# A change to a kernel

A Trainium2 kernel in Tile. Each change is traced through the code before it is run; then its result is given, and at the end why.

## The inputs

The reference program's inputs, by name, type and shape:

~~~text
x: float32 [32, 128, 32, 32]
L0_conv_weight: float32 [128, 128, 3, 3]
L0_conv_bias: float32 [128]
L1_conv_nin_w: float32 [128, 128]
L1_conv_bn1_g: float32 [128]
L1_conv_bn1_b: float32 [128]
L1_conv_bn1_m: float32 [128]
L1_conv_bn1_v: float32 [128]
L1_conv_in_proj_w: float32 [512, 128]
L1_conv_conv_w: float32 [256, 4]
L1_conv_conv_b: float32 [256]
L1_conv_x_proj_w: float32 [40, 256]
L1_conv_dt_proj_w: float32 [256, 8]
L1_conv_dt_proj_b: float32 [256]
L1_conv_A_log: float32 [256, 16]
L1_conv_D: float32 [256]
L1_conv_out_proj_w: float32 [128, 256]
L1_conv_nin2_w: float32 [128, 128]
L1_conv_bn2_g: float32 [128]
L1_conv_bn2_b: float32 [128]
L1_conv_bn2_m: float32 [128]
L1_conv_bn2_v: float32 [128]
L2_conv_conv1_w: float32 [8, 128]
L2_conv_conv1_b: float32 [8]
L2_conv_bn_g: float32 [8]
L2_conv_bn_b: float32 [8]
L2_conv_bn_m: float32 [8]
L2_conv_bn_v: float32 [8]
L2_conv_convh_w: float32 [128, 8]
L2_conv_convh_b: float32 [128]
L2_conv_convw_w: float32 [128, 8]
L2_conv_convw_b: float32 [128]
L2_conv_mlpx_w1: float32 [128, 128]
L2_conv_mlpx_b1: float32 [128]
L2_conv_mlpx_w2: float32 [128, 128]
L2_conv_mlpx_b2: float32 [128]
L2_conv_mlpy_w1: float32 [128, 128]
L2_conv_mlpy_b1: float32 [128]
L2_conv_mlpy_w2: float32 [128, 128]
L2_conv_mlpy_b2: float32 [128]
L2_conv_adjust_w: float32 [128, 256]
L2_conv_mx_in_w: float32 [512, 128]
L2_conv_mx_conv_w: float32 [256, 1, 4]
L2_conv_mx_conv_b: float32 [256]
L2_conv_mx_xproj_w: float32 [40, 256]
L2_conv_mx_dt_w: float32 [256, 8]
L2_conv_mx_dt_b: float32 [256]
L2_conv_mx_Alog: float32 [256, 16]
L2_conv_mx_D: float32 [256]
L2_conv_mx_out_w: float32 [128, 256]
L2_conv_my_in_w: float32 [512, 128]
L2_conv_my_conv_w: float32 [256, 1, 4]
L2_conv_my_conv_b: float32 [256]
L2_conv_my_xproj_w: float32 [40, 256]
L2_conv_my_dt_w: float32 [256, 8]
L2_conv_my_dt_b: float32 [256]
L2_conv_my_Alog: float32 [256, 16]
L2_conv_my_D: float32 [256]
L2_conv_my_out_w: float32 [128, 256]
L3_conv_pre_w: float32 [4, 128]
L3_conv_pre_b: float32 [4]
L3_conv_q_weights: float32 [2, 4, 3]
L3_conv_post_w: float32 [128, 4]
L3_conv_post_b: float32 [128]
~~~

## The kernel

This version passes the check below. Parts that the changes do not touch are left out, as marked.

~~~python
import math
from contextlib import ExitStack
import ml_dtypes
import numpy as np
import concourse.bacc as bacc
import concourse.bass as bass
import concourse.tile as tile
from concourse import mybir
from concourse.bass_utils import run_bass_kernel_spmd
F32 = mybir.dt.float32
BF16 = mybir.dt.bfloat16
AF = mybir.ActivationFunctionType
# ... lines 13 to 15 left out
P = 128
S = 32
HW = S * S
L = S + 3
DS = 16
DTR = 8
NQ = 4
# ... lines 23 to 34 left out
def constants():
    group = np.kron(np.eye(P // 4), np.full((4, 4), 0.25))
    ident = np.eye(P)
    combos = [(1, a, b, c) for a in (1, -1) for b in (1, -1) for c in (1, -1)]
    turns = np.zeros((NQ, 16))
    offset = np.zeros((16, 1))
# ... lines 41 to 44 left out
        offset[t] = 0.25 * (t // 8)
# ... lines 46 to 86 left out
def layout(i):
# ... lines 88 to 90 left out
    out = {
# ... lines 92 to 98 left out
        "nin": np.stack([g("L1_conv_nin_w").T, g("L1_conv_nin2_w").T], axis=1),
        "c1": g("L2_conv_conv1_w").T,
        "chw": np.stack([g("L2_conv_convh_w").T, g("L2_conv_convw_w").T], axis=1),
        "mlp": np.stack(
            [g(f"L2_conv_mlp{a}_w{j}").T for a in "xy" for j in (1, 2)], axis=1
        ),
        "adj": halves(g("L2_conv_adjust_w").T),
# ... lines 106 to 108 left out
        "post": g("L3_conv_post_w").T,
# ... lines 110 to 112 left out
    for name, args, flips in (
        ("m1", [g("L1_conv_" + k) for k in keys1], (False, True)),
        ("mx", [g("L2_conv_mx_" + k) for k in keys2], (False,)),
        ("my", [g("L2_conv_my_" + k) for k in keys2], (False,)),
    ):
        for k, v in mamba_arrays(*args, flips).items():
            out[f"{name}_{k}"] = v
    return {k: np.ascontiguousarray(v) for k, v in out.items()}
def back(ap):
# ... lines 122 to 128 stand in the diff
        return self.pool.tile(shape, dtype, tag=tag, name=name, bufs=self.BUFS.get(tag, 1))
class Mamba:
    def __init__(self, k, pool, name, variants):
        nc, d = k.nc, k.d
        self.zw = pool.tile([P, variants, 2 * P], F32, name=f"{name}_zw")
        self.xw = pool.tile([P, 2, P], F32, name=f"{name}_xw")
        self.dw = pool.tile([P, 2 * P], F32, name=f"{name}_dw")
        self.ow = pool.tile([P, variants, 2, P], F32, name=f"{name}_ow")
        self.pv = pool.tile([P, 2, 3 + DS], F32, name=f"{name}_pv")
        self.wc = pool.tile([P, variants, 4, 2 * P], F32, name=f"{name}_wc")
        self.na = pool.tile([P, 2, DS], F32, name=f"{name}_na")
# ... lines 140 to 146 stand in the diff
            nc.sync.dma_start(cw, d[f"{name}_cw"][:, t].to_broadcast([P, 2 * P]))
            for v in range(variants):
                nc.vector.tensor_tensor(self.wc[:, v, t], uw[:, v], cw, ALU.mult)
        nc.scalar.activation(self.na, self.pv[:, :, 3:], AF.Exp)
        nc.vector.tensor_scalar(self.na, self.na, -1.0, None, ALU.mult)
        for h in range(2):
            nc.vector.tensor_scalar(self.skip[:, h], k.ident, self.vec(2, h), None, ALU.mult)
    def vec(self, which, h):
        return self.pv[:, h, which : which + 1]
class Stage:
    def __init__(self, run, *, pe=0.0, act=0.0, pool=0.0, dve=0.0, takes=False, gap=1, at=0):
# ... lines 158 to 164 stand in the diff
        self.ch = min(512, T)
        self.chunks = [slice(c, c + self.ch) for c in range(0, T, self.ch)]
    def stages(self, at=0):
        k, m, v, T, ch = self.k, self.m, self.v, self.T, self.ch
        nc = k.nc
        n = len(self.chunks)
        blocks = [(h, c) for h in range(2) for c in range(n)]
        def new(tag, dtype=F32, halves=True):
            return k.work.tile([P, 2, T] if halves else [P, T], dtype, tag=tag, name=tag)
        def project(h, c, part):
            def run():
                if (h, c, part) == (0, 0, 0):
                    self.uc = new("uc")
                if part == 0:
                    self.ps = k.mm(ch)
                    k.open += 1
                ps = self.ps
                for j in (2 * part, 2 * part + 1):
                    nc.tensor.matmul(
                        self.view(ps), m.wc[:, v, j, h * P : (h + 1) * P], self.taps(j, c),
                        start=(j == 0), stop=(j == 3),
                    )
# ... lines 187 to 195 stand in the diff
        def small(c):
            def run():
                cs = self.chunks[c]
                ps = k.mm(ch)
                if c == 0:
                    self.dbl = new("dbl", halves=False)
                for h in range(2):
                    nc.tensor.matmul(ps, m.xw[:, h], self.uc[:, h, cs], start=(h == 0), stop=(h == 1))
                k.later(lambda: nc.scalar.copy(self.dbl[:, cs], ps))
            return run
# ... lines 206 to 211 stand in the diff
            self.w = new("sp_w")
            self.rest = self.w[:, 0]
        def split1():
            nc.gpsimd.tensor_tensor(self.rest[64:], self.dbl[64:], self.parts[64:], ALU.subtract)
        def split2():
            nc.gpsimd.tensor_copy(self.parts[64:], self.rest[64:])
        def split3():
            nc.gpsimd.tensor_tensor(self.rest[96:], self.rest[96:], self.parts[96:], ALU.subtract)
        def split4():
            nc.gpsimd.tensor_copy(self.parts[96:], self.rest[96:])
        def rate(h):
            def run():
                if h == 0:
                    self.dt, self.du, self.r = new("dt"), new("du"), new("sp_r")
                for c, cs in enumerate(self.chunks):
                    at = 32 * (2 * h + c)
                    ps = k.mm(ch)
                    nc.tensor.matmul(
                        ps, m.dw[at : at + 32, h * P : (h + 1) * P], self.dbl[at : at + 32, cs],
                        start=True, stop=True,
                    )
                    k.later(parted(h, cs, ps))
            return run
        def parted(h, cs, ps):
            def run():
                nc.scalar.activation(self.du[:, h, cs], ps, AF.Abs, bias=m.vec(1, h))
# ... lines 238 to 245 stand in the diff
                w = self.w[:, h]
                nc.scalar.activation(w, self.du[:, h], AF.Identity, bias=k.one)
                nc.scalar.activation(w, w, AF.Identity, bias=k.less)
            return run
        def total(what, h):
            out, a, b, op = {
                "lost": ("w", "w", "du", ALU.subtract), "rest": ("r", "r", "w", ALU.subtract),
                "dt": ("dt", "dt", "r", ALU.add), "du": ("du", "dt", "uc", ALU.mult),
            }[what]
            def run():
                o, a_, b_ = (getattr(self, t)[:, h] for t in (out, a, b))
                nc.gpsimd.tensor_tensor(o, a_, b_, op)
            return run
        def totals(what):
            return [Stage(total(what, h), pool=2.3) for h in range(2)]
        taken = [
            Stage(project(h, c, part), pe=1.75, act=0.7 + 2.6 * part * c, takes=part == 0, at=at - 14)
            for h, c in blocks for part in range(2)
# ... lines 264 to 275 stand in the diff
        nc = k.nc
        def gate(h, c):
            def run():
                if h == 0 and c == 0:
                    self.sz = k.work.tile([P, 2, T], F32, tag="sz", name="sz")
                cs = self.chunks[c]
                ps = k.mm(self.ch)
                nc.tensor.matmul(
                    self.view(ps), m.zw[:, self.v, h * P : (h + 1) * P], self.here(c),
# ... lines 285 to 291 stand in the diff
        return [
            Stage(gate(h, c), pe=0.9, act=0.6 + 2.6 * c, takes=True)
            for h in range(2) for c in range(len(self.chunks))
        ]
class Plan:
    RATES = (1.3, 1.9, 1.2, 0.6)
    def __init__(self, k):
        self.k, self.streams = k, []
        self.credit = list(self.RATES)
    def add(self, stages, start, end):
        if stages:
            self.streams.append({"left": list(stages), "last": start - 1, "start": start, "end": end})
    def slot(self, i):
        k = self.k
        self.credit = [min(c + r, 2.0 * r) for c, r in zip(self.credit, self.RATES)]
        def slack(s):
            return (s["end"] - i) / len(s["left"])
        for s in sorted((s for s in self.streams if s["start"] <= i), key=slack):
            stage = s["left"][0]
            if i < max(stage.at, s["last"] + stage.gap):
                continue
            if stage.takes and k.open > 1:
# ... lines 314 to 316 left out
            stage.run()
            self.credit = [c_ - c for c, c_ in zip(stage.cost, self.credit)]
            s["last"] = i
            s["left"].pop(0)
        late = [s for s in self.streams if s["left"] and s["end"] < i]
        assert not late, (i, [(s["start"], s["end"], len(s["left"])) for s in late])
        self.streams = [s for s in self.streams if s["left"]]
    def alone(self):
        k, i = self.k, 10**6
        while self.streams:
            for s in list(self.streams):
                if not k.sticky:
                    k.flush()
                s["left"].pop(0).run()
                if not s["left"]:
                    self.streams.remove(s)
            if not k.sticky:
                k.flush()
# ... lines 335 to 343 stand in the diff
        self.steps = steps
        for i in range(3):
            self.load(i)
        self.decay(0)
        self.decay(1)
        self.spread(0)
        self.input(0)
        for i in range(len(steps)):
            self.decay(i + 2)
            if not k.sticky:
                k.flush()
            self.spread(i + 1)
# ... lines 356 to 366 stand in the diff
        if not self.has(i):
            return
        k, (w, h, n) = self.k, self.steps[i]
        self.cc[i] = t = k.work.tile([P, w.T], F32, tag="cc", name="cc")
        k.nc.sync.dma_start(t, w.rows[n : n + 1].to_broadcast([P, w.T]))
    def decay(self, i):
        if not self.has(i):
# ... lines 374 to 379 stand in the diff
    def spread(self, i):
        if not self.has(i):
# ... lines 382 to 391 stand in the diff
        k.nc.vector.tensor_tensor(t, w.du[:, h], t, ALU.mult)
    def scan(self, i):
        k, (w, h, n) = self.k, self.steps[i]
        way = back if w.reverse else (lambda ap: ap)
        self.hh[i] = t = k.work.tile([P, w.T], F32, tag="hh", name="hh")
        k.nc.vector.tensor_tensor_scan(
            way(t), way(self.da.pop(i)), way(self.bu.pop(i)), 0.0, ALU.mult, ALU.add
        )
    def weigh(self, i):
        k, (w, h, n) = self.k, self.steps[i]
        t = self.hh[i]
        k.nc.gpsimd.tensor_tensor(t, t, self.cc.pop(i), ALU.mult)
    def add(self, i):
        if not self.has(i):
            return
        k, (w, h, n) = self.k, self.steps[i]
        nc, m = k.nc, w.m
        t = self.hh.pop(i)
        if n == 0:
            self.y = []
            for c, cs in enumerate(w.chunks):
                y = k.psy.tile([P, w.ch], F32, tag=f"y{c}", name=f"y{c}")
                self.y.append(y)
                nc.tensor.matmul(y, m.skip[:, h], w.uc[:, h, cs], start=True, stop=False)
                if not w.first:
                    nc.tensor.matmul(y, k.ident, self.carry[:, h, cs], start=False, stop=False)
        for y, cs in zip(self.y, w.chunks):
            nc.tensor.matmul(y, k.ident, t[:, cs], start=False, stop=(n == DS - 1))
        if n < DS - 1:
            return
        if not w.last:
            if h == 0:
                self.carry = k.work.tile([P, 2, w.T], F32, tag="carry", name="carry")
# ... lines 425 to 443 stand in the diff
    def flush(self):
        found, self.waiting, self.sticky = self.waiting, [], False
        for read in found:
            read()
    def group_stats(self, xt, pool, mv=None):
        nc = self.nc
        st = pool.tile([P, 2, 6], F32, tag="gn_st", name="gn_st")
        for j in range(2):
            nc.vector.bn_stats(st[:, j], xt[:, j * 512 : (j + 1) * 512])
        ag = pool.tile([P, 2], F32, tag="gn_ag", name="gn_ag")
        nc.vector.bn_aggr(ag, st.rearrange("p a b -> p (a b)"))
        if mv is None:
            mv = pool.tile([P, 2], F32, tag="gn_mv", name="gn_mv")
        ps = self.mm()
# ... lines 458 to 461 left out
        nc.vector.scalar_tensor_tensor(dv, dv, dv, ag[:, 1:2], ALU.mult, ALU.add)
        ps = self.mm()
        nc.tensor.matmul(ps[:, 0:1], self.group, dv, start=True, stop=True)
        nc.scalar.activation(dv, ps[:, 0:1], AF.Sqrt, bias=self.eps)
# ... lines 466 to 473 left out
        nc.scalar.activation(sc, v, AF.Sqrt, bias=self.eps[:rows])
# ... lines 475 to 483 left out
    def stats_stages(self, xt, pool, mv):
        nc = self.nc
        t = {}
        def sums():
            st = pool.tile([P, 2, 6], F32, tag="gn_st", name="gn_st")
# ... lines 489 to 494 left out
            nc.tensor.matmul(t["ps"][:, 0:1], self.group, t["ag"][:, 0:1], start=True, stop=True)
            self.later(spread)
        def spread():
            nc.vector.tensor_copy(mv()[:, 0:1], t["ps"][:, 0:1])
# ... lines 499 to 504 left out
            nc.tensor.matmul(t["ps"][:, 0:1], self.group, t["dv"], start=True, stop=True)
            self.later(deviation)
        def deviation():
            nc.vector.tensor_scalar(t["dv"], t["ps"][:, 0:1], 1e-5, None, ALU.add)
            nc.gpsimd.tensor_tensor(mv()[:, 1:2], t["dv"], self.power, ALU.pow)
        return [
            Stage(sums, dve=1.6), Stage(mean, pe=0.3, takes=True, gap=2),
            Stage(variance, pe=0.3, takes=True, gap=3),
        ]
    def run(self):
        tc, nc, d = self.tc, self.nc, self.d
        with ExitStack() as ctx:
            cst = ctx.enter_context(tc.tile_pool(name="cst", bufs=1))
            self.dram = ctx.enter_context(tc.tile_pool(name="dram", bufs=2, space=bass.MemoryType.DRAM))
            cbig = cst.tile([P, 2 * P], F32, name="cbig")
            nc.sync.dma_start(cbig, d["cbig"])
            self.group, self.ident = cbig[:, :P], cbig[:, P:]
            self.sel = cst.tile([P, DS, P], BF16, name="sel")
            nc.sync.dma_start(self.sel, d["sel"])
            self.vecs = cst.tile([P, len(VEC)], F32, name="vecs")
            nc.scalar.dma_start(self.vecs, d["vec"])
            self.eps = cst.tile([P, 1], F32, name="eps")
            nc.vector.memset(self.eps, 1e-5)
            self.one = cst.tile([P, 1], F32, name="one")
            nc.vector.memset(self.one, 1.0)
            self.less = cst.tile([P, 1], F32, name="less")
# ... lines 531 to 537 stand in the diff
                self.psm = scans.enter_context(tc.tile_pool(name="psm", bufs=2, space=PSUM))
                self.psb = scans.enter_context(tc.tile_pool(name="psb", bufs=2, space=PSUM))
# ... lines 540 to 545 stand in the diff
    def vec(self, name):
        i = VI[name]
        return self.vecs[:, i : i + 1]
    def images(self):
        tc, nc, d = self.tc, self.nc, self.d
        with ExitStack() as ctx:
            par = ctx.enter_context(tc.tile_pool(name="par", bufs=1))
            img = ctx.enter_context(tc.tile_pool(name="img", bufs=2))
# ... lines 554 to 558 left out
            bn = [
                self.fold_bn(par, f"bn{j}", *(self.vec(f"L1_conv_bn{j}_{c}") for c in "gbmv"), P)
# ... lines 561 to 570 left out
            def layer0(im):
                hpad = im.hpad
                def load():
                    im.xt = img.tile([P, HW], F32, tag="xt", name="xt")
# ... lines 575 to 577 left out
                    im.mv = img.tile([P, 2], F32, tag="gn_mv", name="gn_mv")
# ... lines 579 to 587 left out
                def conv(c, row):
                    def run():
                        if row == 0:
                            im.ps = self.mm()
                            self.open += 1
                        for jj in range(3):
                            nc.tensor.matmul(
                                im.ps.rearrange("p (h w) -> p h w", w=S), w0[:, 3 * row + jj],
                                xpad[:, 16 * c + row : 16 * c + row + 16, jj : jj + S],
                                start=(row == 0 and jj == 0), stop=(row == 2 and jj == 2),
                            )
                        if row == 2:
                            self.open -= 1
                            self.later(added(c, im.ps))
# ... lines 602 to 607 left out
                def normal():
                    im.g2 = img.tile([P, HW], F32, tag="tmp", name="g2")
                    normalized(im.g2, im.xt)
                def inner(c):
                    def run():
                        ps = self.mm()
                        nc.tensor.matmul(
                            ps, nin[:, 0], im.g2[:, c * 512 : (c + 1) * 512], start=True, stop=True
                        )
                        self.later(
                            lambda: nc.scalar.activation(
                                hpad[:, 3 + c * 512 : 3 + (c + 1) * 512], ps, AF.Relu,
                                bias=bn[0][1], scale=bn[0][0],
                            )
                        )
                    return run
                stats = self.stats_stages(lambda: im.xt, img, lambda: im.mv)
                return [
                    Stage(load), *stats, Stage(pad, act=1.2, gap=2),
                    *(Stage(conv(c, r), pe=2.6, takes=r == 0) for c in range(2) for r in range(3)),
                    *stats, Stage(normal, act=1.2, gap=2),
                    *(Stage(inner(c), pe=0.9, act=0.8, takes=True) for c in range(2)),
                ]
            def way_out(im, w):
                def run(c):
                    def run():
                        cs = slice(c * 512, (c + 1) * 512)
                        if w.v == 0 and c == 0:
                            im.o = img.tile([P, HW], F32, tag="tmp", name="o")
# ... lines 637 to 643 stand in the diff
                        self.later(
                            lambda: nc.vector.scalar_tensor_tensor(
                                into, ps, 0.25, had, ALU.mult, ALU.add
                            )
                        )
                    return run
                return [Stage(run(c), pe=1.75, dve=0.7, takes=True) for c in range(2)]
            def end(im):
                def inner(c):
                    def run():
                        cs = slice(c * 512, (c + 1) * 512)
                        ps = self.mm()
                        nc.tensor.matmul(ps, nin[:, 1], im.o[:, cs], start=True, stop=True)
                        self.later(
                            lambda: nc.scalar.activation(
                                im.o[:, cs], ps, AF.Relu, bias=bn[1][1], scale=bn[1][0]
                            )
                        )
                    return run
                def total():
                    nc.gpsimd.tensor_tensor(im.xt, im.xt, im.o, ALU.add)
                    nc.sync.dma_start(
                        self.x2[im.idx : im.idx + 1].rearrange("a p l -> p (a l)"), im.xt
                    )
                    im.st = img.tile([P, 2 * L + 2], F32, tag="means", name="st")
                    nc.gpsimd.memset(im.st, 0.0)
                def rows():
                    nc.vector.tensor_reduce(
                        im.st[:, 3:L], im.xt.rearrange("p (h w) -> p h w", w=S), AX.X, ALU.add
                    )
                def columns():
                    nc.vector.tensor_reduce(
                        im.st[:, L + 3 : 2 * L], im.xt.rearrange("p (h w) -> p w h", w=S),
                        AX.X, ALU.add,
                    )
                def means():
                    st, mv = im.st, im.st[:, 2 * L :]
# ... lines 681 to 689 stand in the diff
                    Stage(total, pool=2.4, gap=2), Stage(rows, dve=1.3, gap=2),
                    Stage(columns, dve=1.3), *stats, Stage(means, dve=0.5, gap=2),
                ]
            images, ways, plan = [], [], Plan(self)
            for j in range(self.n):
                im = Image()
                im.idx, im.hpad = j, hpads[j % 2]
                images.append(im)
                for v in range(2):
                    for r in range(2):
                        def taps(t, c, hp=im.hpad, r=r):
                            at = (6 - t if r else t) + c * 512
                            return hp[:, at : at + 512]
                        def here(c, hp=im.hpad):
                            return hp[:, 3 + c * 512 : 3 + (c + 1) * 512]
# ... lines 705 to 730 stand in the diff
                plan.alone()
    def attention(self, right):
        tc, nc, d = self.tc, self.nc, self.d
        T = self.n * S
        ch = min(512, T)
        per = ch // S
        with ExitStack() as ctx:
            par = ctx.enter_context(tc.tile_pool(name="par2", bufs=1))
            ms = [Mamba(self, par, "mx", 1), Mamba(self, par, "my", 1)]
# ... lines 740 to 750 left out
            self.circuit(right, par)
            view = lambda ps: ps.rearrange("p (n l) -> p n l", l=S)
            chunks = [(c, slice(c * ch, (c + 1) * ch)) for c in range(T // ch)]
            biases = [self.vec("L2_conv_convh_b"), self.vec("L2_conv_convw_b")]
            g8s, ways = [], []
            both8 = self.work.tile([8, 2, T], F32, tag="carry", name="g8")
            for a, m in enumerate(ms):
                def taps(t, c, a=a):
# ... lines 759 to 761 left out
                for c, cs in chunks:
                    ps = self.mm(ch)
                    nc.tensor.matmul(view(ps[:8]), c1, taps(3, c), start=True, stop=True)
                    nc.scalar.activation(g8[:, cs], ps[:8], AF.Gelu, bias=sh, scale=sc)
                ways.append(
                    Direction(
                        self, m, 0, taps, lambda c, taps=taps: taps(3, c), view, T, segment=S
                    )
                )
            def maps(a):
                def part(c, cs):
                    def run():
                        ps = self.mm(ch)
                        nc.tensor.matmul(ps, chw[:, a], g8s[a][:, cs], start=True, stop=True)
                        nc.scalar.activation(
                            self.maps[:, c * per : (c + 1) * per, a * S : (a + 1) * S],
                            view(ps), AF.Sigmoid, bias=biases[a],
                        )
                    return run
                return [Stage(part(c, cs), pe=0.9, act=0.7, takes=True) for c, cs in chunks]
            def out(a):
                axis = "xy"[a]
                t = {}
                def gate(c, cs):
                    if c == 0:
                        t[1] = self.work.tile([P, T], F32, tag="dbl", name="t1")
# ... lines 788 to 794 stand in the diff
                        lambda: nc.scalar.activation(t[1][:, cs], ps, AF.Sigmoid, bias=biases[a])
                    )
                def inner(c, cs):
                    if c == 0:
                        t[2] = self.work.tile([P, T], F32, tag="sp_r", name="t2")
                    ps = self.mm(ch)
                    nc.tensor.matmul(ps, mlp[:, 2 * a], t[1][:, cs], start=True, stop=True)
                    self.later(
                        lambda: nc.scalar.activation(
                            t[2][:, cs], ps, AF.Gelu, bias=self.vec(f"L2_conv_mlp{axis}_b1")
                        )
                    )
                def outer(c, cs):
                    ps = self.mm(ch)
                    nc.tensor.matmul(ps, mlp[:, 2 * a + 1], t[2][:, cs], start=True, stop=True)
                    self.later(
                        lambda: nc.scalar.activation(
                            self.maps[:, c * per : (c + 1) * per, (2 + a) * S : (3 + a) * S],
                            view(ps), AF.Identity, bias=self.vec(f"L2_conv_mlp{axis}_b2"),
                        )
                    )
                return [
                    Stage(lambda part=part, c=c, cs=cs: part(c, cs), pe=1.8, act=0.7, takes=True, gap=2 - c)
                    for part in (gate, inner, outer) for c, cs in chunks
                ]
            with tc.manual_schedule():
                each = Steps.SLOTS
                plan = Plan(self)
                ahead = ways[1].stages()
                done = 5 * T // ch
                plan.add(ways[0].stages() + ahead[:done], 0, 0)
                plan.alone()
                for a, w in enumerate(ways):
                    plan.add(w.gates(), a * each + 1, a * each + 14)
                    plan.add(maps(a), a * each + 4, a * each + 28)
                plan.add(ahead[done:], 1, each - 4)
                plan.add(out(0), each + 2, 2 * each - 2)
                Steps(self).run(ways, plan)
                plan.add(out(1), 0, 0)
                plan.alone()
    def sine(self, pool, name, turns, rows, cols):
        nc = self.nc
        k = pool.tile([rows, cols], F32, name=name)
        nc.vector.tensor_scalar(k, turns, MAGIC, None, ALU.add)
        nc.vector.tensor_scalar(k, k, MAGIC, None, ALU.subtract)
        nc.vector.tensor_tensor(turns, turns, k, ALU.subtract)
        nc.scalar.activation(turns, turns, AF.Sin, scale=TWO_PI)
    def circuit(self, keep, pool):
        nc, d = self.nc, self.d
        small = keep.tile([16, 65], F32, name="csmall")
        nc.sync.dma_start(small, d["csmall"])
        signs, offset, start, ez = small[:NQ, 0:16], small[:, 16:17], small[:, 17:33], small[:NQ, 33:65]
# ... lines 847 to 854 left out
        self.wt = keep.tile([P, 16], F32, name="wt")
        ps = self.mm()
# ... lines 857 to 859 left out
        ps = self.mm()
# ... lines 861 to 863 left out
        ps = self.mm()
# ... lines 865 to 875 left out
        sa, sb, st, ca, cb, ct = (ang[:, i] for i in range(6))
        u = pool.tile([16, 6, g], F32, name="u")
        for at, (x, y, neg) in enumerate(
            ((ca, ct, 1), (sa, ct, 1), (sa, ct, -1), (cb, st, 1), (cb, st, -1), (sb, st, 1))
        ):
# ... lines 881 to 891 left out
        for layer in range(2):
            for w in range(NQ):
# ... lines 894 to 898 left out
                for i in range(2):
                    for part in range(2):
                        dst = split(new, part, i)
                        begun = False
                        for j in range(2):
                            re, im, nim = (t[:, gate : gate + 1] for t in mats[i][j])
# ... lines 905 to 928 left out
    def tail(self):
        tc, nc, d = self.tc, self.nc, self.d
        with ExitStack() as ctx:
            par = ctx.enter_context(tc.tile_pool(name="par3", bufs=1))
            img = ctx.enter_context(tc.tile_pool(name="img3", bufs=3))
# ... lines 934 to 1002 left out
~~~

## The check

Each version is built for the chip and then run in the instruction-level simulator with its race detector on. The run must end, and the outputs must be finite and agree with the reference within bounds. A version can fail by a data race, a semaphore race, a deadlock, NaN or inf, wrong values, a read of memory that it has not written, or a refusal by the build. The simulator fills memory that was never written with NaN and refuses most reads of bytes that still belong to an earlier tile. Tile gives a tile its slot at its first write; tiles of one tag take their slots in the order in which the code first writes them, while other ready work may be reordered; a deadlock over slots is found when the kernel is built. The race detector takes semaphore waits and drains, with what follows from them, as order. Queue order serves between TensorE's matmuls and transposes, except in the row-tile case below; on another engine it does not order a compute instruction's write after an earlier compute instruction's read, whatever the distance. It also counts as data races, when nothing orders them, two engines on one PSUM bank and 32-partition quadrant, reads included; two matmuls from different row tiles of one tiling mode into one bank and quadrant; and two Pool instructions in which different Q7 cores both read or both write the same 16 partitions, the cores being counted from each operand's start partition. A wait on an engine's compute instruction covers its earlier compute instructions. Most reads of SBUF or PSUM bytes last written under another tensor's name are refused, padding included.

## Change 1, to the kernel above

~~~diff
--- before.py
+++ after.py
@@ -122,7 +122,9 @@
     step, count = ap.ap[-1]
     return bass.AP(ap.tensor, ap.offset + step * (count - 1), [*ap.ap[:-1], (-step, count)])
 class Work:
-    BUFS = {"uc": 2, "dt": 2, "du": 2, "parts": 2, "cc": 4, "da": 4, "hh": 3}
+    BUFS = {
+        "uc": 2, "dt": 2, "du": 2, "parts": 2, "cc": 3, "da": 4, "hh": 3, "bt": 2, "but": 2,
+    }
     def __init__(self, pool):
         self.pool = pool
     def tile(self, shape, dtype, tag, name):
@@ -140,7 +142,7 @@
         self.skip = pool.tile([P, 2, P], F32, name=f"{name}_skip")
         for key in ("zw", "xw", "dw", "ow", "pv"):
             nc.scalar.dma_start(getattr(self, key), d[f"{name}_{key}"])
-        uw = k.work.tile([P, variants, 2 * P], F32, name=f"{name}_uw", tag="gated")
+        uw = k.work.tile([P, variants, 2 * P], F32, name=f"{name}_uw", tag="sz")
         nc.sync.dma_start(uw, d[f"{name}_uw"])
         for t in range(4):
             cw = k.work.tile([P, 2 * P], F32, name=f"{name}_cw{t}", tag="cc")
@@ -158,7 +160,9 @@
         self.run, self.cost = run, (pe, act, pool, dve)
         self.takes, self.gap, self.at = takes, gap, at
 class Direction:
-    def __init__(self, k, m, v, taps, here, view, T, *, reverse=False, first=True, last=True, segment=None):
+    def __init__(self, k, m, v, taps, here, view, T, *, reverse=False, first=True, last=True, segment=None,
+                 turned=False):
+        self.turned = turned
         self.k, self.m, self.v, self.T = k, m, v, T
         self.taps, self.here, self.view = taps, here, view
         self.reverse, self.first, self.last, self.segment = reverse, first, last, segment
@@ -187,9 +191,7 @@
                 if part == 1:
                     k.open -= 1
                     k.later(
-                        lambda: nc.scalar.activation(
-                            self.uc[:, h, self.chunks[c]], ps, AF.Silu, bias=m.vec(0, h)
-                        ),
+                        lambda: k.silu(self.uc[:, h, self.chunks[c]], ps, bias=m.vec(0, h)),
                         more=c + 1 < n,
                     )
             return run
@@ -206,6 +208,17 @@
         def keep():
             self.rows = k.dram.tile([DS, T], F32, tag="rows", name="rows")
             nc.sync.dma_start(self.rows, self.dbl[:DS])
+        def turn():
+            ps = k.mm()
+            for b in range(T // P):
+                nc.tensor.matmul(
+                    ps[:, 32 * b : 32 * (b + 1)], self.dbl[32:64, b * P : (b + 1) * P],
+                    k.ident[32:64, 32:64], start=True, stop=True, is_transpose=True,
+                )
+            self.bt = k.work.tile([P, T // P, 32], F32, tag="bt", name="bt")
+            k.later(
+                lambda: nc.scalar.copy(self.bt.rearrange("p b n -> p (b n)"), ps[:, : T // 4])
+            )
         def split0():
             self.parts = new("parts", BF16, halves=False)
             nc.gpsimd.tensor_copy(self.parts, self.dbl)
@@ -238,8 +251,10 @@
                 nc.scalar.activation(self.r[:, h, cs], ps, AF.Relu, bias=m.vec(1, h))
             return run
         def expo():
+            k.exps()
             nc.scalar.activation(self.du, self.du, AF.Exp, scale=-1.0)
         def log():
+            k.exps()
             nc.scalar.activation(self.dt, self.du, AF.Ln, bias=k.one)
         def rounded(h):
             def run():
@@ -264,12 +279,34 @@
         ]
         small_ = [Stage(small(c), pe=1.75, act=0.6, takes=True, gap=1 if c else 3) for c in range(n)]
         return [
-            *taken, *small_, Stage(keep, gap=2), Stage(split0, pool=1.1),
+            *taken, *small_, Stage(keep, gap=2),
+            *([Stage(turn, pe=0.9, act=0.5, takes=True)] if self.turned else []),
+            Stage(split0, pool=1.1),
             Stage(rate(0), pe=1.2, act=2.8, takes=True, at=at + 1),
             Stage(split1, pool=2.3), Stage(rate(1), pe=1.2, act=2.8, takes=True),
             Stage(split2, pool=1.1), Stage(expo, act=1.9, gap=2), Stage(split3, pool=2.3),
             Stage(split4, pool=1.1), *(Stage(rounded(h), act=2.2) for h in range(2)),
-            *totals("lost"), Stage(log, act=4.5), *totals("rest"), *totals("dt"), *totals("du"),
+            *totals("lost"), Stage(log, act=1.9), *totals("rest"), *totals("dt"), *totals("du"),
+        ]
+    def turns(self):
+        k = self.k
+        nc, B = k.nc, self.T // P
+        def turn(h, g):
+            def run():
+                if (h, g) == (0, 0):
+                    self.dut = k.work.tile([P, 2, B, P], F32, tag="dut", name="dut")
+                ps = k.mm()
+                for b in range(4):
+                    at = (4 * g + b) * P
+                    nc.tensor.matmul(
+                        ps[:, b * P : (b + 1) * P], self.du[:, h, at : at + P], k.ident,
+                        start=True, stop=True, is_transpose=True,
+                    )
+                into = self.dut[:, h, 4 * g : 4 * g + 4].rearrange("p b d -> p (b d)")
+                k.later(lambda: nc.scalar.copy(into, ps))
+            return run
+        return [
+            Stage(turn(h, g), pe=0.5, act=0.6, takes=True) for h in range(2) for g in range(B // 4)
         ]
     def gates(self):
         k, m, T = self.k, self.m, self.T
@@ -285,7 +322,7 @@
                     start=True, stop=True,
                 )
                 k.later(
-                    lambda: nc.scalar.activation(self.sz[:, h, cs], ps, AF.Silu),
+                    lambda: k.silu(self.sz[:, h, cs], ps),
                     more=c + 1 < len(self.chunks),
                 )
             return run
@@ -335,9 +372,10 @@
         k.flush()
 class Steps:
     SLOTS = 2 * DS
+    TURNED = range(7, 2 * DS, 3)
     def __init__(self, k):
         self.k = k
-        self.cc, self.da, self.hh, self.bu = {}, {}, {}, {}
+        self.cc, self.da, self.hh, self.bu, self.but = {}, {}, {}, {}, {}
     def run(self, ways, plan):
         k = self.k
         steps = [(w, h, n) for w in ways for h in range(2) for n in range(DS)]
@@ -356,11 +394,14 @@
             self.scan(i)
             self.input(i + 1)
             plan.slot(i)
+            self.scale(i + 3)
             self.weigh(i)
             self.add(i - 1)
             self.load(i + 3)
         self.add(len(steps) - 1)
         k.flush()
+    def turned(self, i):
+        return self.steps[i][0].turned and i % self.SLOTS in self.TURNED
     def has(self, i):
         return 0 <= i < len(self.steps)
     def load(self, i):
@@ -374,6 +415,7 @@
             return
         k, (w, h, n) = self.k, self.steps[i]
         self.da[i] = t = k.work.tile([P, w.T], F32, tag="da", name="da")
+        k.exps()
         k.nc.scalar.activation(t, w.dt[:, h], AF.Exp, scale=w.m.na[:, h, n : n + 1])
         if w.segment:
             k.nc.gpsimd.memset(t[:, 0 :: w.segment], 0.0)
@@ -382,10 +424,25 @@
             return
         k, (w, h, n) = self.k, self.steps[i]
         self.bu[i] = t = k.psb.tile([P, w.T], F32, tag="bu", name="bu")
+        if self.turned(i):
+            but = self.but.pop(i)
+            for b in range(w.T // P):
+                k.nc.tensor.matmul(
+                    t[:, b * P : (b + 1) * P], but[:, b], k.ident,
+                    start=True, stop=True, is_transpose=True,
+                )
+            return
         for cs in w.chunks:
             k.nc.tensor.matmul(t[:, cs], k.sel[:, n], w.parts[:, cs], start=True, stop=True)
+    def scale(self, i):
+        if not self.has(i) or not self.turned(i):
+            return
+        k, (w, h, n) = self.k, self.steps[i]
+        self.but[i] = t = k.work.tile([P, w.T // P, P], F32, tag="but", name="but")
+        for b in range(w.T // P):
+            k.nc.scalar.activation(t[:, b], w.dut[:, h, b], AF.Copy, scale=w.bt[:, b, n : n + 1])
     def input(self, i):
-        if not self.has(i):
+        if not self.has(i) or self.turned(i):
             return
         k, (w, h, n) = self.k, self.steps[i]
         t = self.bu[i]
@@ -425,19 +482,25 @@
             for y, cs in zip(self.y, w.chunks):
                 nc.scalar.copy(self.carry[:, h, cs], y)
         else:
-            if h == 0:
-                w.gated = k.work.tile([P, 2, w.T], F32, tag="gated", name="gated")
             for y, cs in zip(self.y, w.chunks):
-                nc.vector.tensor_tensor(w.gated[:, h, cs], y, w.sz[:, h, cs], ALU.mult)
+                nc.vector.tensor_tensor(w.sz[:, h, cs], y, w.sz[:, h, cs], ALU.mult)
 class Kernel:
     def __init__(self, tc, d, out):
         self.tc, self.nc, self.d, self.out = tc, tc.nc, d, out
         self.n = out.shape[0]
         self.waiting, self.open, self.sticky = [], 0, False
+        self.plain = False
     def mm(self, cols=512):
         if len(self.waiting) + self.open > 1:
             self.flush()
         return self.psm.tile([P, cols], F32, tag="mm", name="mm")
+    def silu(self, *args, **kw):
+        self.nc.scalar.activation(*args, AF.Silu, **kw)
+        self.plain = False
+    def exps(self):
+        if not self.plain:
+            self.nc.scalar.preload_act_table_set("natural_log_exp_and_others")
+        self.plain = True
     def later(self, read, more=False):
         self.waiting.append(read)
         self.sticky = more
@@ -531,7 +594,7 @@
             nc.vector.memset(self.less, -1.0)
             self.power = cst.tile([P, 1], F32, name="power")
             nc.vector.memset(self.power, -0.5)
-            self.means = cst.tile([P, self.n, 2 * L + 2], F32, name="means")
+            self.stats = self.dram.tile([P, self.n, 2 * L + 2], F32, name="stats", bufs=1)
             self.x2 = self.dram.tile([self.n, P, HW], F32, name="x2", bufs=1)
             with ExitStack() as scans:
                 self.work = Work(scans.enter_context(tc.tile_pool(name="work", bufs=1)))
@@ -540,6 +603,8 @@
                 self.psy = scans.enter_context(tc.tile_pool(name="psy", bufs=1, space=PSUM))
                 self.images()
                 right = ctx.enter_context(tc.tile_pool(name="maps", bufs=1, side="right"))
+                self.means = right.tile([P, self.n, 2 * L + 2], F32, name="means")
+                nc.sync.dma_start(self.means, self.stats)
                 self.maps = right.tile([P, self.n, 4 * S], F32, name="maps")
                 self.attention(right)
             self.tail()
@@ -637,7 +702,7 @@
                         ps = self.mm()
                         for h in range(2):
                             nc.tensor.matmul(
-                                ps, m.ow[:, w.v, h], w.gated[:, h, cs], start=(h == 0), stop=(h == 1)
+                                ps, m.ow[:, w.v, h], w.sz[:, h, cs], start=(h == 0), stop=(h == 1)
                             )
                         into = im.o[:, cs]
                         had = into if w.v else im.hpad[:, 3 + c * 512 : 3 + (c + 1) * 512]
@@ -681,9 +746,7 @@
                     both = st[:, : 2 * L].rearrange("p (a l) -> p a l", a=2)[:, :, 3:]
                     nc.vector.tensor_scalar(both, both, 1.0 / S, mv[:, 0:1], ALU.mult, ALU.subtract)
                     nc.vector.tensor_scalar(both, both, mv[:, 1:2], None, ALU.mult)
-                    nc.vector.tensor_copy(
-                        self.means[:, im.idx : im.idx + 1].rearrange("p a b -> p (a b)"), st
-                    )
+                    nc.sync.dma_start(self.stats[:, im.idx], st)
                 stats = self.stats_stages(lambda: im.xt, img, lambda: im.st[:, 2 * L :])
                 return [
                     *(Stage(inner(c), pe=0.9, act=0.8, takes=True, gap=2 - c) for c in range(2)),
@@ -705,26 +768,28 @@
                         ways.append(
                             Direction(
                                 self, m, v, taps, here, lambda ps: ps, HW,
-                                reverse=bool(r), first=r == 0, last=r == 1,
+                                reverse=bool(r), first=r == 0, last=r == 1, turned=True,
                             )
                         )
             with tc.manual_schedule():
-                plan.add(layer0(images[0]) + ways[0].stages() + ways[1].stages()[:12], 0, 0)
+                plan.add(layer0(images[0]) + ways[0].stages() + ways[1].stages()[:11], 0, 0)
                 plan.alone()
                 each = Steps.SLOTS
                 for k, w in enumerate(ways):
                     j, q = divmod(k, 4)
                     at = k * each
+                    plan.add(w.turns(), max(at - 3, 0), at + 3)
                     if w.last:
-                        plan.add(w.gates(), at - 12, at + 14)
+                        plan.add(w.gates(), at - 11, at + 14)
                     if q == 2:
-                        plan.add(way_out(images[j], ways[k - 1]), at + 2, at + 20)
+                        plan.add(way_out(images[j], ways[k - 1]), at + 2, at + 14)
                     if q == 0 and j:
-                        plan.add(way_out(images[j - 1], ways[k - 1]) + end(images[j - 1]), at + 2, at + 28)
+                        plan.add(way_out(images[j - 1], ways[k - 1]), at + 2, at + 14)
+                        plan.add(end(images[j - 1]), at + 16, at + 34)
                     if q == 1 and j + 1 < self.n:
                         plan.add(layer0(images[j + 1]), at + 2, at + 48)
                     if k + 1 < len(ways):
-                        done = 0 if k else 12
+                        done = 0 if k else 11
                         plan.add(ways[k + 1].stages(at)[done:], at - 14, at + each - 5)
                 Steps(self).run(ways, plan)
                 plan.add(way_out(images[-1], ways[-1]) + end(images[-1]), 0, 0)
@@ -788,7 +853,7 @@
                     ps = self.mm(ch)
                     for h in range(2):
                         nc.tensor.matmul(
-                            ps, ms[a].ow[:, 0, h], ways[a].gated[:, h, cs], start=(h == 0), stop=False
+                            ps, ms[a].ow[:, 0, h], ways[a].sz[:, h, cs], start=(h == 0), stop=False
                         )
                     nc.tensor.matmul(ps, chw[:, a], g8s[a][:, cs], start=False, stop=True)
                     self.later(
~~~

### Trace

1. The hunks in order.
 - `BUFS`: `cc` 4 to 3, new `bt` 2 and `but` 2. `sz` and `dut` have no entry, so they get `.get(tag, 1)` = 1 slot.
 - `Mamba`: `uw` moves from tag `gated` to `sz`.
 - `Direction`: flag `turned`. Silu goes through `k.silu`.
 - `turn`: transposes `dbl[32:64]` into an `mm` bank, then into `bt`.
 - `expo`, `log`, `decay`: call `k.exps()`.
 - `stages`: one more stage when turned. `turns`: fills `dut` from `du`.
 - `Steps`: `TURNED`, `scale`, `but`. A turned `spread` writes the finished product to `bu`, and `input` skips it.
 - `add`: the product with `y` lands in `w.sz`. `gated` is gone.
 - `means`: moves to pool `maps`, fed through the DRAM tile `stats`.
 - `images`: `way_out` reads `sz`; the starts and ends of the streams move.
 - `attention`: `out` reads `ways[a].sz`. Its plan lines do not change.

2. `turn`: is each operand legal? `dbl[32:64, 128 columns]` and `ident[32:64, 32:64]` both lie on partitions 32 to 63. The output is [128, 32] fp32. Eight blocks fill 256 columns, 1 KiB of one bank, all from one row tile. Nothing accumulates there, so repeated `start=True` clears no sum that is needed. The copy reads `ps[:, :256]`, all written. Which row holds which B lies in omitted lines.

3. `bt` with two slots: can way k+2 ask for one while way k still reads? Let A be the start of way k+1. Its successor's stages cannot come earlier than A-14 to A-7 (eight `project`), A-4 and A-3 (`small`), A-1 (`keep`), A (`turn`). The last `scale` of way k is for step A-1 and is issued in slot A-4. The slot is free by then. For way 1, `[:11]` is 8+2+1 stages, and `[11:]` starts at `turn`, so the two slices meet.

4. `dut` with one slot: `turns` starts at at-3, after the last old read in slot at-4. The first `scale` reads `h=0` in slot at+4. Can a sticky `later` hold its copy back? Four stages run at one per slot, and `late` allows the last no later than at+4, so the second runs by at+2. By the `mm` call of the fourth, at the latest, that copy is flushed. In the unlucky case of a fourth stage in at+4, that call still precedes `self.scale(i + 3)`. `h=1` is first scaled in slot at+13. This closes.

5. `but`: trips by hand. Step 7 is scaled in slot 4 and popped in slot 6; step 10 is scaled in slot 7; step 31 is scaled in 28 and popped in 30. Two slots suffice. In the turned `spread`, `but[:, b]` is [time, d] and its transpose is [d, time], so all 1024 columns of `bu` are written as du·B and the scan reads them. Skipping `input` is right.

6. `cc` with three slots: `load(3)` is issued after `weigh(0)` in slot 0, in a middle slot i after `weigh(i)`, and in the last slots `has` stops it. At most three are live. The DMA waits only on work already issued.

7. `stats`: `st` is memset whole (72 columns) and then filled, each image stores its own index, and `means` loads all of it under its own name before `tail`. The edge through DRAM belongs to a pool tile. The SBUF total cannot be formed: `gated` gives back 8 KiB and `cc` 4 KiB, while `dut` takes 8, `but` 8 and `bt` 2.

8. `sz` in `images`: `gates` for way 1 start at 21. `add` multiplies into `sz[:, 0]` in slot 48, after the gates' end at 46. `way_out` for way 1 starts at 66 and ends by 78, or 79 with the `late` slack. The next `sz`, for way 3, is first written from slot 96-11 = 85 on. The single slot is free. The tightened end +14 is what closes it.

9. `end` now runs at+16 to at+34. `inner` at 17 and 18, `total` 20, `rows` 22, `columns` 23, `sums` 24, `means` from 31. The `xt` of the image after next loads in slot at+34 at the earliest, behind the last `xt` read. Lines 314 to 316 decide the exact credit test, so exact lateness cannot be computed.

10. `sz` in `attention`: does the same separation hold? Here both ways have gates: `plan.add(w.gates(), a * each + 1, a * each + 14)`, with each = 32. Way 1's gates start in slot 33. The reader of way 0's result is `out(0)`, added at `each + 2` = 34. Its first stage has `gap=2 - c` = 2 and `last` = 33, so slot 35, and the chunk after it 36. The matmul there reads `ways[a].sz[:, h, cs]`.

11. Can the gates of way 1 slip behind it? In slot 33 way 1's `ahead` has ended (28), as has `maps(0)` (28). The gates are the only stream eligible, cost pe 0.9 and act at most 3.2 against recovered credit, and `k.open` is 0. So `gate(0, 0)` runs in slot 33, creates a new `sz`, and takes an `mm` bank. Its Silu is the first write to the new tile and stands in `waiting`. With two chunks it is sticky, the second gate in slot 34 clears that, and the flush at the top of slot 35 issues both Silus. With one chunk it is issued in slot 34.

12. What does that Silu wait for? Tag `sz` has one slot, held by way 0's tile until its last accessor. The last accessors are `add(31)` in slot 32 and the `out(0)` matmuls in slots 35 and later. Those matmuls write a bank from `self.mm(ch)`. `psm` has two banks, and the gate matmuls' banks are released only by the Silus that wait. The matmul waits for a bank, the Silu waits for the matmul. The decays behind the Silu on ScalarE stop as well. Before the change `gated` had its own slot, and its second tile was first written around slot 48, by `add` for step 47.

13. Weighing: steps 2 to 9 close on the printed lines but for the B rows, the SBUF total and exact lateness. Steps 10 to 12 give a cycle over the single `sz` slot that follows from the fixed schedule, and such a cycle is found when the kernel is built, ahead of any value or race. The forecast is a deadlock between the Silu of way 1's gates and the `out(0)` matmuls on way 0's `sz`.

Verdict before the run: it deadlocks (chance of passing: 5 in 100).

### Result

The version deadlocked.

~~~text
DeadlockException: Deadlock detected!
Tile sz_91869 (needed by I-91900, InstActivation from kernel.py::498) is waiting for a slot of tag 'sz' (without tag= or offset=, a tile's tag is its name) of pool 'work' (bufs=1); all of that tag's slots are held by sz_91345.
Tile mm_91909 (needed by I-91910, InstMatmult from kernel.py::855) is waiting for a slot of tag 'mm' (without tag= or offset=, a tile's tag is its name) of pool 'psm' (bufs=2); all of that tag's slots are held by mm_91870, mm_91890.
Tile cc_91939 (needed by I-91940, InstDMACopy from kernel.py::412) is waiting for a slot of tag 'cc' (without tag= or offset=, a tile's tag is its name) of pool 'work' (bufs=3); all of that tag's slots are held by cc_91879, cc_91895, cc_91918.
If the tiles on a line above must be live at the same time, raise bufs= for their tag or give some of them another tag.
  line 1064, in kernel: nc = build(arrays)
  line 1059, in build: with tile.TileContext(nc) as tc:
~~~

## Trying a fix

Steps 10 to 12 found it. The first line's `sz_91869` is the tile of way 1's Silu, with `sz_91345` way 0's. `mm_91909` is the bank of the `out(0)` matmul, with `mm_91870` and `mm_91890` left to the two waiting Silus. The `cc` line follows.

~~~diff
--- before.py
+++ after.py
@@ -891,5 +891,5 @@
                 plan.alone()
                 for a, w in enumerate(ways):
-                    plan.add(w.gates(), a * each + 1, a * each + 14)
+                    plan.add(w.gates(), a * (each + 6) + 1, a * each + 14)
                     plan.add(maps(a), a * each + 4, a * each + 28)
                 plan.add(ahead[done:], 1, each - 4)
~~~

Way 1's gates now start in slot 39, after the `out(0)` matmuls in 35 and 36, so its Silu waits only on earlier work. Up to four gate stages must fit slots 39 to 46, before `add(47)` multiplies in slot 48; their lowest slack puts them first. Risks are the omitted credit test, which could delay either stream, and whatever value or race fault the deadlock hid, such as the row layout behind `turn`. These leave a pass likelier than not. Chance of passing: 77 in 100.

The patched version passed the check.

The pass confirms that starting way 1's gates in slot 39 removes the cycle; it was not run on a chip. The patch cures the fault for the check and gives up the gates' starts in slots 33 to 38. "must fit slots 39 to 46" is too strict: `late` tests `s["end"] < i`, so the last may run in slot 47. The order still rests on slot numbers and a left-out credit test. No printed place needs the same mend.

## Why change 1 failed

The deciding rule is that a tile gets its slot at its first write, and tiles of one tag are first written in code order. It comes from the check's description. Way 1's first Silu needs the one `sz` slot, which stays with way 0's tile until the `out(0)` matmuls have read it. Those matmuls need an `mm` bank, and both banks hold gate results that only the waiting Silus read. The gate tiles come first in code order, so the matmuls cannot take a bank ahead of them. Before the change `gated` had its own slot, and the old `sz` was last read in slot 32, ahead of way 1's gates.

On a chip. The build stops while the instructions are being ordered, so no program exists and nothing reaches a chip.

The trace in hindsight. Steps 10 to 12 decided it and hold. The message names the held slots and the two waiting instructions of the cycle; slots 33 and 35 come from the printed code.

Step 11 left one or two chunks open. The ids make two likely: the second held `mm` tile is numbered before the waiting Silu, whereas one chunk would have issued that Silu at the top of slot 34, before another gate.

Step 2 left the B rows, and step 9 the credit test, to omitted lines. The deadlock did not settle the B rows; the patched version passed with both untouched, so its values agree and no plan stream ran late. It also passed with `cc` at three slots, which fits step 6.

To carry over. When a result is moved into a buffer that already has a single-slot tag, list the new last readers in every schedule that uses it and check that the next tile's first write is issued after them, or else that none of them needs a slot or a result held up behind that write. This matters above all where the plan lines did not change.
